# A change to a kernel

A Trainium2 kernel in raw Bass. Each change is traced through the code before it is run; then its result is given, and at the end why.

## The inputs

From the reference program:

~~~python
kernel_name = 'mk_decoder_preln_d1_seqx_r8_87e9a8'
~~~

The reference program's inputs, by name, type and shape:

~~~text
x: float32 [8, 128, 512]
ctx_4096: float32 [8, 128, 512]
L0_attn_Wqkv: float32 [512, 544]
L0_attn_Wo: float32 [512, 512]
L0_ffn_A_w: float32 [512, 512]
L0_ffn_B_w: float32 [512, 512]
L0_ffn_Wq_w: float32 [16, 512]
L0_ffn_keys: float32 [64, 16]
~~~

## The kernel

This version passes the check below. Parts that the changes do not touch are left out, as marked.

~~~python
from contextlib import ExitStack
import concourse.bass as bass
from concourse import mybir
F32 = mybir.dt.float32
F32R = mybir.dt.float32r
BF16 = mybir.dt.bfloat16
ALU = mybir.AluOpType
ACT = mybir.ActivationFunctionType
AX = mybir.AxisListType
NB, S, D = 8, 128, 512
NC = D // 128
HEADS, HD = 32, 16
HC = 128 // HD
EXPERTS, RANK, RDIM = 64, 8, 16
TAPS, TOPK = 9, 16
SCALING = 32.0 / TOPK
EPS = 1e-5
LOW = -3.0e38
# ... lines 19 to 28 stand in the diff
            return st.enter_context(nc.sbuf_tensor(name, shape, dt))
        def pb(name, dt=F32):
            return st.enter_context(nc.psum_tensor(name, [128, 512], dt))
# ... lines 32 to 49 stand in the diff
        maskt = sb("maskt", [128, 128], BF16)
        half_neg = sb("half_neg", [128, 1])
        stats1 = sb("stats1", [128, 6]); mv1 = sb("mv1", [128, 2]); ve1 = sb("ve1", [128, 1]); rstd1 = sb("rstd1", [128, 1])
# ... lines 53 to 107 stand in the diff
            body(1, 0, None)
            body(2, 1, 0)
            with eng.Fori(3, NB) as i:
                body(i, i - 1, i - 2)
            body(None, NB - 1, NB - 2)
            body(None, None, NB - 1)
        @block.sync
        def _(sp):
            sp.dma_start(x_all[:, 0, :], x[0]).then_inc(s["in_x0"], 16)
            sp.dma_start(mat[:, IDENT, :], mats[:, IDENT, :]).then_inc(s["in_ident"], 16)
            sp.dma_start(w_qkv[:, :, :], wqkv.rearrange("(k p) n -> p k n", p=128)).then_inc(s["in_wqkv"], 16)
            sp.dma_start(bmask[:, :], blockmask).then_inc(s["in_small"], 16)
            sp.dma_start(idb[:, :], identb).then_inc(s["in_small"], 16)
# ... lines 121 to 144 stand in the diff
            turns(sp, body)
            sp.wait_ge(s["out_done"], 16 * NB)
        @block.gpsimd
        def _(pool):
            pool.memset(half_neg[:, :], -0.5).then_inc(s["const_ready"], 1)
# ... lines 150 to 166 stand in the diff
            rstd(0, "mvr1", "vadd1", "rstdr1", mv1, ve1, rstd1)
            pool.wait_ge(s["in_wqkv"], 16)
            for j in range(HC):
                pool.tensor_copy(w_krep[:, :, j, :], w_qkv[:, :, HEADS * HD:HEADS * HD + HD]).then_inc(s["krep_ready"], 1)
            turns(pool, body)
        @block.scalar
        def _(act):
            def copy(dst, src):
                return act.activation(dst, src, ACT.Copy)
            def body(a, b, c):
                if a is not None:
                    act.wait_ge(s["xnT_ps"], a + 1)
                    freed(act, "kv_ps", a)
                    copy(xn_t[:, :, :], P[0][:, :]).then_inc(s["xnT_ready"], 1)
                if b is not None:
                    act.wait_ge(s["fctx_ps"], b * 4 + 1)
                    freed(act, "pe_ready", b)
                    copy(fv[:, :], P[5][:, :]).then_inc(s["fctx_ready"], 1)
                    act.wait_ge(s["fctx_ps"], b * 4 + 2)
# ... lines 186 to 198 stand in the diff
                    act.wait_ge(s["sc_ps"], c + 1)
                    copy(sc[:, :], P[6][:, 128:128 + EXPERTS]).then_inc(s["sc_ready"], 1)
                if b is not None:
                    freed(act, "po_ready", b)
                    act.wait_ge(s["fctx_ps"], b * 4 + 3)
                    copy(gv[:, :], P[5][:, :]).then_inc(s["fctx_ready"], 1)
# ... lines 205 to 207 left out
                if b is not None:
                    act.wait_ge(s["fctx_ps"], b * 4 + 4)
                    copy(gvx[:, :], P[5][:, :]).then_inc(s["fctx_ready"], 1)
                    act.wait_ge(s["corr_ps"], b + 1)
                    freed(act, "wtap_step", b * 3)
# ... lines 213 to 219 stand in the diff
                    for n in range(NC):
                        act.activation(ecorr[:, n, :], corr[:, n, :], ACT.Exp, bias=negtop[:, n:n + 1]).then_inc(s["ecorr_ready"], 1)
                for n, j in enumerate(JORDER):
                    if a is not None:
                        if n == 0:
                            freed(act, "pv_ps", a)
                        act.wait_ge(s["kl_ps"], a * 8 + n + 1)
                        act.activation(probs[:, j, :], P[n % 2][:, :], ACT.Exp).then_inc(s["exp_ready"], 1)
# ... lines 228 to 233 stand in the diff
            def moments(n, src, stats, mv, stat, mvr):
                dve.bn_stats(stats[:, :], src).then_inc(s[stat], 1)
                hold(dve, stat, n + 1)
                dve.bn_aggr(mv[:, :], stats[:, :]).then_inc(s[mvr], 1)
            def normalize(n, dst, src, mv, rs, rstdr, ready):
                dve.wait_ge(s[rstdr], n + 1)
# ... lines 240 to 246 stand in the diff
                dve.wait_ge(s["top_c"], c * 6 + 1)
                dve.tensor_scalar(negs[:, :], st8a[:, 0:1], -1.0, None, ALU.mult).then_inc(s["top_c"], 1)
                dve.match_replace(sc2[:, :], st8a[:, :], sc[:, :], LOW).then_inc(s["top_c"], 1)
                hold(dve, "top_c", c * 6 + 3)
                dve.max(st8b[:, :], sc2[:, :]).then_inc(s["top_c"], 1)
                hold(dve, "top_c", c * 6 + 4)
                dve.match_replace(sc3[:, :], st8b[:, :], sc2[:, :], LOW).then_inc(s["top_c"], 1)
                dve.wait_ge(s["top_c"], c * 6 + 5)
                dve.wait_ge(s["esc_ready"], c + 1)
                dve.scalar_tensor_tensor(out=gate[:, :], in0=sc3[:, :], scalar=PICKED, in1=esc[:, :], op0=ALU.is_lt,
                                         op1=ALU.mult).then_inc(s["top_c"], 1)
                dve.wait_ge(s["top_c"], c * 6 + 6)
                dve.tensor_reduce(gsum[:, :], gate[:, :], AX.X, ALU.add).then_inc(s["gate_step"], 1)
                dve.wait_ge(s["gate_step"], c * 3 + 1)
                dve.reciprocal(grec[:, :], gsum[:, :]).then_inc(s["gate_step"], 1)
                dve.wait_ge(s["gate_step"], c * 3 + 2)
                dve.tensor_scalar(gate2[:, :], gate[:, :], grec[:, :], SCALING, ALU.mult, ALU.mult).then_inc(s["gate_step"], 1)
                dve.wait_ge(s["gate_step"], c * 3 + 3)
                dve.wait_ge(s["z_ps"], c + 1)
                dve.tensor_tensor(zg[:, :].rearrange("p (e r) -> p e r", r=RANK), P[7][:, :].rearrange("p (e r) -> p e r", r=RANK),
                                  gate2[:, :].rearrange("p (e o) -> p e o", o=1).broadcast_to([128, EXPERTS, RANK]),
                                  ALU.mult).then_inc(s["zg_ready"], 1)
            def delays(b):
                hold(dve, "corr_ready", b + 1)
                for n in range(NC):
                    dve.max(top8[:, n, :], corr[:, n, :]).then_inc(s["top_a"], 1)
                dve.wait_ge(s["top_a"], b * 5 + 4)
                dve.tensor_scalar(negtop[:, :], top8[:, :, 0], -1.0, None, ALU.mult).then_inc(s["top_a"], 1)
                for n in range(NC):
                    dve.match_replace(corr2[:, n, :], top8[:, n, :], corr[:, n, :], LOW).then_inc(s["top_b"], 1)
                for n in range(NC):
                    hold(dve, "top_b", b * 13 + n + 1)
                    dve.max(next8[:, n, :], corr2[:, n, :]).then_inc(s["top_b"], 1)
                dve.wait_ge(s["top_b"], b * 13 + 8)
# ... lines 281 to 290 stand in the diff
                dve.wait_ge(s["wtap_step"], b * 3 + 2)
                dve.reciprocal(wrec[:, :], wsum[:, :]).then_inc(s["wtap_step"], 1)
                dve.wait_ge(s["wtap_step"], b * 3 + 3)
                dve.tensor_tensor(wtap[:, :, :], wtap[:, :, :], wrec[:, :].rearrange("p (n o) -> p n o", o=1).broadcast_to([128, NC, S]),
                                  ALU.mult).then_inc(s["wtap_ready"], 1)
            def body(a, b, c):
                if b is not None:
# ... lines 298 to 318 stand in the diff
                    hold(dve, "a_done", b + 1)
                    moments(b, x_all[:, b, :], stats2, mv2, "stat2", "mvr2")
                if a is not None:
                    row_max(a, 0)
# ... lines 323 to 333 stand in the diff
                    dve.tensor_scalar(nm_hi[:, :], P[2][0:HEADS, 0:S], -1.0, None, ALU.mult).then_inc(s["nmax_ready"], 1)
                    dve.wait_ge(s["nmax_ready"], a * 2 + 1)
                    dve.scalar_tensor_tensor(out=nm_lo[:, :], in0=P[2][0:HEADS, 0:S], scalar=-1.0, in1=nm_hi[:, :],
                                             op0=ALU.mult, op1=ALU.subtract).then_inc(s["nmax_ready"], 1)
                if b is not None:
                    dve.wait_ge(s["fq_ps"], b + 1)
# ... lines 340 to 347 stand in the diff
                    dve.wait_ge(s["xnT_ps"], a + 1)
                    normalize(a + 1, xn[:, :], x_all[:, a + 1, :], mv1, rstd1, "rstdr1", "xn_ready")
                if c is not None:
                    dve.wait_ge(s["ffn_ps"], c + 1)
# ... lines 352 to 359 stand in the diff
                    dve.tensor_tensor(po2[:, :], P[5][:, :], gvx[:, :], ALU.mult).then_inc(s["po_ready"], 1)
                    dve.wait_ge(s["inv_ps"], b + 1)
                    dve.tensor_tensor(x_all[:, b, :], x_all[:, b, :], P[4][:, :], ALU.add).then_inc(s["b_done"], 1)
                    hold(dve, "b_done", b + 1)
# ... lines 364 to 374 stand in the diff
        def _(pe):
            ident = mat[:, IDENT, :]
            def transposes(bank, src, signal):
# ... lines 378 to 393 stand in the diff
                ch, hf = n // 2, n % 2
                pe.matmul(P[n % 2][:, :], q_hi[:, ch, :], kb_hi[:, 4 * hf:4 * hf + 4, :], start=True, stop=False)
                pe.matmul(P[n % 2][:, :], idb[:, :], tab[:, ch, 4 * hf:4 * hf + 4, :], start=False, stop=True).then_inc(s["ql_ps"], 1)
# ... lines 397 to 412 stand in the diff
                    pe.wait_ge(s["xn_ready"], a + 1)
                    freed(pe, "exp_ready", a * 8)
# ... lines 415 to 425 stand in the diff
                    if first:
                        pe.wait_ge(s["in_wqkv"], 16)
                    pe.wait_ge(s["xnT_ready"], a + 1)
                    for n in range(NC):
                        for k in range(NC):
                            last = pe.matmul(P[1][:, n * S:(n + 1) * S], w_qkv[:, k, n * 128:(n + 1) * 128], xn_t[:, k, :],
                                             start=(k == 0), stop=(k == NC - 1))
                    last.then_inc(s["q_ps"], 1)
                    if first:
                        pe.wait_ge(s["krep_ready"], HC)
                    for k in range(NC):
                        pe.matmul(P[0][:, 0:S], w_krep[:, k, :, :], xn_t[:, k, :], start=(k == 0), stop=(k == NC - 1))
                    for k in range(NC):
                        last = pe.matmul(P[0][:, S:S + HD], xn_t[:, k, :], w_qkv[:, k, HEADS * HD + HD:], start=(k == 0), stop=(k == NC - 1))
                    last.then_inc(s["kv_ps"], 1)
# ... lines 441 to 453 stand in the diff
                if first:
                    pe.wait_ge(s["in_small"], 16 * 2)
                    pe.wait_ge(s["in_tab"], 16)
# ... lines 457 to 459 left out
                if c is not None:
                    pe.wait_ge(s["hT_ready"], c + 1)
                    for k in range(NC):
                        last = pe.matmul(P[6][0:RDIM, 0:S], w_rq[:, k, :], h_t[:, k, :], start=(k == 0), stop=(k == NC - 1))
                    last.then_inc(s["rq_ps"], 1)
                    freed(pe, "c_done", c)
                if a is not None:
# ... lines 467 to 473 stand in the diff
                            pe.wait_ge(s["rq_ready"], c + 1)
# ... lines 475 to 479 left out
                if b is not None:
                    context(b, GV, 2)
                    pe.wait_ge(s["qn_ready"], b + 1)
                    freed(pe, "b_done", b)
# ... lines 484 to 492 stand in the diff
                    for n in range(NC):
                        ch = slice(n * 128, (n + 1) * 128)
                        pe.matmul(P[4][:, ch], pr1[:, ch], mat[:, CR1, :], start=True, stop=False)
                        last = pe.matmul(P[4][:, ch], pr2[:, ch], mat[:, CR2, :], start=False, stop=True)
                    last.then_inc(s["corr_ps"], 1)
                if c is not None:
                    pe.wait_ge(s["zg_ready"], c + 1)
# ... lines 500 to 509 stand in the diff
                    if b is not None and n == WT_AT:
                        pe.wait_ge(s["wtap_ready"], b + 1)
                        transposes(4, wtap[:, :, :].rearrange("p n t -> p (n t)"), "wT_ps")
                    if b is not None and n == WT_AT + 1:
                        pe.wait_ge(s["wT_ready"], b + 1)
                        pe.matmul(P[4][:, :], mat[:, FWD, :], wtap_t[:, :], start=True, stop=True).then_inc(s["fw_ps"], 1)
                        pe.wait_ge(s["fctx_ready"], b * 4 + 4)
# ... lines 517 to 524 stand in the diff
                if a is not None:
# ... lines 526 to 528 left out
                    for half in range(2):
                        pe.wait_ge(s["exp_ready"], a * 8 + 4 * half + 4)
                        for bank, lhs in ((2, vpad), (3, onesp)):
                            for j in JORDER[4 * half:4 * half + 4]:
                                g = 32 * (j // 2)
                                last = pe.matmul(P[bank][g:g + 32, :], lhs[:, j % 2, :], probs[:, j, :], start=(half == 0), stop=(half == 1))
                    last.then_inc(s["pv_ps"], 1)
            pe.wait_ge(s["in_ident"], 16)
            turns(pe, body)
def _constants():
    import numpy as np
    L, hlf = S, S // 2
    t = np.arange(L)[:, None].astype(np.float64)
# ... lines 542 to 548 left out
    fv = fwd.copy()
# ... lines 550 to 558 left out
    cr1 = base1.copy()
    cr1[0] = 0.0
    cr2 = np.concatenate([se, -se], 0)
    cr2[0] = 1.0 / L
    cr2[hlf] = 0.0
    ei1 = base1.copy()
    ei1[0] = 1.0 / L
    ei2 = np.concatenate([-se, se], 0)
    ei2[0] = 0.0
    ei2[hlf] = 0.0
    co, so = 2 * np.cos(wo_.T * tt) / L, 2 * np.sin(wo_.T * tt) / L
    oi1 = np.concatenate([co, co], 0)
    oi2 = np.concatenate([-so, so], 0)
    mats = np.stack([fwd, fv, swap, gv, gvx, gwd, cr1, cr2, ei1 / 2, ei2 / 2, oi1 / 2, oi2 / 2, np.eye(L)], 1).astype(np.float32)
    bf = mybir.dt.np(BF16)
    slopes = ((2.0 ** (-2.0 ** (-(np.log2(HEADS) - 3)))) ** np.arange(1, HEADS + 1)).astype(np.float32)
    pos = np.arange(S)
# ... lines 576 to 594 stand in the diff
    import concourse.bacc as bacc
    from concourse.bass_utils import run_bass_kernel_spmd
    nc = bacc.Bacc("TRN2", target_bir_lowering=False, num_devices=1)
    arrays = {
        "x": x, "ctx": ctx_4096, "wqkv": L0_attn_Wqkv, "wo": L0_attn_Wo, "a_t": np.asarray(L0_ffn_A_w).T,
        "b_t": np.asarray(L0_ffn_B_w).T, "wq_t": np.asarray(L0_ffn_Wq_w).T, "keys_t": np.asarray(L0_ffn_keys).T,
        **_constants(),
    }
    arrays = {f"in_{n}": np.ascontiguousarray(v) for n, v in arrays.items()}
    args = [nc.dram_tensor(n, v.shape, mybir.dt.from_np(v.dtype), kind="ExternalInput").ap() for n, v in arrays.items()]
    out = nc.dram_tensor("out", (NB, S, D), F32, kind="ExternalOutput").ap()
    decoder_layer(nc, *args, out)
    r = run_bass_kernel_spmd(nc, [arrays], core_ids=[0])
    return r.results[0]["out"]
~~~

## The check

Each version is built for the chip and then run in the instruction-level simulator with its race detector on. The run must end, and the outputs must be finite and agree with the reference within bounds. A version can fail by a data race, a semaphore race, a deadlock, NaN or inf, wrong values, a read of memory that it has not written, or a refusal by the build. The simulator fills memory that was never written with NaN and refuses most reads of bytes that still belong to an earlier tile.

## Change 1, to the kernel above

~~~diff
--- before.py
+++ after.py
@@ -19,10 +19,13 @@
 PICKED = -1.0e38
 (FWD, FV, FVX, GV, GVX, GWD, CR1, CR2, EI1, EI2, OI1, OI2, IDENT) = range(13)
 NMATS = 13
-NCONST = 5
+NCONST = 4
 WT_AT = 4
+PAIRS = [(0, 0), (0, 1), (0, 2), (1, 0), (1, 1), (2, 0)]
+QROWS = len(PAIRS) * HD
+KROWS = QROWS + 5
 JORDER = [0, 2, 4, 6, 1, 3, 5, 7]
-def decoder_layer(nc, x, ctx_in, wqkv, wo, a_t, b_t, wq_t, keys_t, mats, table, rank_l, rank_r, blockmask, ones_pad, identb, causal, out):
+def decoder_layer(nc, x, ctx_in, wqkv, wo, a_t, b_t, wq_t, keys_t, mats, table, rank_l, rank_r, blockmask, parts, ones_pad, identb, causal, out):
     st = ExitStack()
     with st:
         def sb(name, shape, dt=F32):
@@ -32,18 +35,21 @@
         def sem(name):
             return st.enter_context(nc.semaphore(name))
         x_all = sb("x_all", [128, NB + 1, D])
-        ctx_all = sb("ctx_all", [128, NB, D])
+        ctx_raw = sb("ctx_raw", [128, D])
         mat = sb("mat", [128, NMATS, 128])
         w_qkv = sb("w_qkv", [128, NC, HEADS * HD + 2 * HD])
         w_krep = sb("w_krep", [128, NC, HC, HD])
-        w_o = sb("w_o", [128, NC, D])
-        w_a = sb("w_a", [128, NC, D])
-        w_b = sb("w_b", [128, NC, D])
+        stage = sb("stage", [128, NC, D])
+        w_o = [sb(f"w_o{h}", [128, NC, D], F32R) for h in range(2)]
+        w_a = [sb(f"w_a{h}", [128, NC, D], F32R) for h in range(2)]
+        w_b = [sb(f"w_b{h}", [128, NC, D], F32R) for h in range(2)]
+        mctx = [sb(f"mctx{h}", [128, 4, 128], F32R) for h in range(2)]
+        ctx_h = [sb(f"ctx_h{h}", [128, D], F32R) for h in range(2)]
         w_rq = sb("w_rq", [128, NC, RDIM])
         w_keys = sb("w_keys", [RDIM, EXPERTS])
         tab = sb("tab", [128, NC, HC, S], BF16)
         rank_lhs = sb("rank_lhs", [128, 128], BF16)
-        rank_rhs = sb("rank_rhs", [128, NC, HC, S], BF16)
+        part_mask = sb("part_mask", [128, 3])
         bmask = sb("bmask", [128, HC])
         onesp = sb("onesp", [128, 2, 32])
         idb = sb("idb", [128, 128], BF16)
@@ -53,55 +59,64 @@
         xn = sb("xn", [128, D])
         xn_t = sb("xn_t", [128, NC, S])
         q_hi = sb("q_hi", [128, NC, S], F32R)
-        q_lo = sb("q_lo", [128, NC, S], F32R)
+        q_part = [sb(f"q_part{n}", [128, NC * S], BF16) for n in range(3)]
+        q_rest = sb("q_rest", [128, NC * S])
         k_hi = sb("k_hi", [128, S], F32R)
-        k_lo = sb("k_lo", [128, S])
+        k_f = sb("k_f", [128, S])
+        k_part = [sb(f"k_part{n}", [128, S], BF16) for n in range(3)]
+        k_rest = sb("k_rest", [128, S])
+        k_stack = [sb(f"k_stack{n}", [128, S], BF16) for n in range(3)]
         kb_hi = sb("kb_hi", [128, HC, S], F32R)
-        kb_lo = sb("kb_lo", [128, HC, S], F32R)
+        q_stack = sb("q_stack", [KROWS, HC, NC, S], BF16)
         vpad = sb("vpad", [128, 2, 32])
-        rowmax = sb("rowmax", [128, HEADS])
+        rowmax = sb("rowmax", [128, HC, NC])
         nm_hi = sb("nm_hi", [HEADS, S], BF16)
         nm_lo = sb("nm_lo", [HEADS, S], BF16)
         probs = sb("probs", [128, HC, NC * S])
         rsum = sb("rsum", [128, D])
-        attn_t = sb("attn_t", [128, D])
+        attn_h = [sb(f"attn_h{h}", [128, D], F32R) for h in range(2)]
         stats2 = sb("stats2", [128, 6]); mv2 = sb("mv2", [128, 2]); ve2 = sb("ve2", [128, 1]); rstd2 = sb("rstd2", [128, 1])
         qn = sb("qn", [128, D])
         fv = sb("fv", [128, D]); fvx = sb("fvx", [128, D]); gv = sb("gv", [128, D]); gvx = sb("gvx", [128, D])
         pr1 = sb("pr1", [128, D]); pr2 = sb("pr2", [128, D])
-        corr = sb("corr", [128, NC, S]); corr2 = sb("corr2", [128, NC, S]); corr3 = sb("corr3", [128, NC, S])
+        corr = sb("corr", [128, NC, S]); corr2 = sb("corr2", [128, NC, S])
         top8 = sb("top8", [128, NC, 8]); next8 = sb("next8", [128, NC, 8]); ninth = sb("ninth", [128, NC, 8])
         negtop = sb("negtop", [128, NC])
         ecorr = sb("ecorr", [128, NC, S])
         wtap = sb("wtap", [128, NC, S]); wsum = sb("wsum", [128, NC]); wrec = sb("wrec", [128, NC])
         wtap_t = sb("wtap_t", [128, D])
-        pe1 = sb("pe1", [128, D]); pe2 = sb("pe2", [128, D]); po1 = sb("po1", [128, D]); po2 = sb("po2", [128, D])
+        po1 = sb("po1", [128, D]); po2 = sb("po2", [128, D])
         stats3 = sb("stats3", [128, 6]); mv3 = sb("mv3", [128, 2]); ve3 = sb("ve3", [128, 1]); rstd3 = sb("rstd3", [128, 1])
         hn = sb("hn", [128, D])
         h_t = sb("h_t", [128, NC, S])
+        h_h = [sb(f"h_h{h}", [128, NC, S], F32R) for h in range(2)]
         rq_t = sb("rq_t", [RDIM, S])
         sc = sb("sc", [128, EXPERTS]); sc2 = sb("sc2", [128, EXPERTS]); sc3 = sb("sc3", [128, EXPERTS])
         st8a = sb("st8a", [128, 8]); st8b = sb("st8b", [128, 8]); negs = sb("negs", [128, 1])
         esc = sb("esc", [128, EXPERTS]); gate = sb("gate", [128, EXPERTS]); gsum = sb("gsum", [128, 1]); grec = sb("grec", [128, 1])
         gate2 = sb("gate2", [128, EXPERTS])
         zg = sb("zg", [128, D])
-        zg_t = sb("zg_t", [128, NC, S])
+        zg_h = [sb(f"zg_h{h}", [128, NC, S], F32R) for h in range(2)]
+        q_dram = nc.dram_tensor("q_parts", (3, 128, NC * S), BF16).ap()
         P = [pb(f"bank{i}") for i in range(8)]
-        names = """held krep_ready in_ident in_ctx0 in_rank in_x0 in_x in_ctx in_mat in_wqkv in_wo in_wa in_wb in_wr in_small in_tab const_ready
-            stat1 mvr1 vadd1 rstdr1 xn_ready xnT_ps xnT_ready q_ps qhi_ready qlo_ready kv_ps khi_ready klo_ready kb_ready v_ready
+        names = """held krep_ready in_ident in_rank in_x0 in_x in_ctx in_mat in_wqkv in_wo in_wa in_wb in_wr in_small in_tab const_ready
+            stat1 mvr1 vadd1 rstdr1 xn_ready xnT_ps xnT_ready q_ps qhi_ready q1_ready qrest_ready q2_ready q3_ready kv_ps khi_ready kf_ready kstep kstack_ready kb_ready v_ready q_sent q_stacked attn_f attn_hi hT_hi hT_lo zgT_hi wsplit mctx_ready ctx_hi ctx_ready
             ql_ps ql_max maxT_ps nmax_ready rank_ready kl_ps exp_ready pv_ps rsum_ready attn_ready wo_ps a_done
             stat2 mvr2 vadd2 rstdr2 qn_ready fq_ps fctx_ps fctx_ready pr_ready corr_ps corr_ready top_a top_b ecorr_ready wtap_step wtap_ready
             wT_ps wT_ready fw_ps pe_ready fwo_ps po_ready inv_ps b_done
             stat3 mvr3 vadd3 rstdr3 hn_ready hT_ps hT_ready z_ps rq_ps rq_ready sc_ps sc_ready top_c esc_ready gate_step zg_ready zgT_ps zgT_ready
             ffn_ps c_done out_done""".split()
         s = {n: sem(n) for n in names}
-        def freed(eng, name, value):
-            if not isinstance(value, int) or value > 0:
-                eng.wait_ge(s[name], value)
         def hold(eng, name, value):
             eng.wait_ge(s[name], value)
             if not isinstance(value, int):
                 eng.sem_inc(s["held"], 1)
+        def freed(eng, name, value, alone=False):
+            if not isinstance(value, int) or value > 0:
+                if alone:
+                    hold(eng, name, value)
+                else:
+                    eng.wait_ge(s[name], value)
         block = st.enter_context(nc.Block())
         def turns(eng, body):
             body(0, None, None)
@@ -121,24 +136,36 @@
             sp.dma_start(tab[:, :, :, :], table).then_inc(s["in_tab"], 16)
             sp.dma_start(rank_lhs[:, :], rank_l).then_inc(s["in_rank"], 16)
             sp.dma_start(maskt[:, :], causal).then_inc(s["in_rank"], 16)
-            sp.wait_ge(s["const_ready"], NCONST)
-            sp.dma_start(rank_rhs[0:3, :, :, :], rank_r).then_inc(s["in_rank"], 16)
+            sp.dma_start(q_stack[QROWS:QROWS + 3, :, :, :], rank_r).then_inc(s["in_rank"], 16)
+            sp.dma_start(part_mask[:, :], parts).then_inc(s["in_rank"], 16)
             sp.dma_start(onesp[:, :, :], ones_pad).then_inc(s["in_rank"], 16)
             sp.dma_start(mat[:, 0:IDENT, :], mats[:, 0:IDENT, :]).then_inc(s["in_mat"], 16)
-            sp.dma_start(ctx_all[:, 0, :], ctx_in[0]).then_inc(s["in_ctx0"], 16)
-            sp.dma_start(w_o[:, :, :], wo.rearrange("(k p) n -> p k n", p=128)).then_inc(s["in_wo"], 16)
+            sp.dma_start(stage[:, :, :], wo.rearrange("(k p) n -> p k n", p=128)).then_inc(s["in_wo"], 16)
             sp.dma_start(x_all[:, 1:NB, :], x[1:NB].rearrange("b t d -> t b d")).then_inc(s["in_x"], 16)
-            sp.dma_start(ctx_all[:, 1:NB, :], ctx_in[1:NB].rearrange("b t d -> t b d")).then_inc(s["in_ctx"], 16)
             sp.dma_start(w_rq[:, :, :], wq_t.rearrange("(k p) n -> p k n", p=128)).then_inc(s["in_wr"], 16)
             sp.dma_start(w_keys[:, :], keys_t).then_inc(s["in_wr"], 16)
-            sp.dma_start(w_a[:, :, :], a_t.rearrange("(k p) n -> p k n", p=128)).then_inc(s["in_wa"], 16)
-            sp.dma_start(w_b[:, :, :], b_t.rearrange("(k p) n -> p k n", p=128)).then_inc(s["in_wb"], 16)
             def body(a, b, c):
                 if a is not None:
+                    freed(sp, "ctx_ready", a, alone=True)
+                    sp.dma_start(ctx_raw[:, :], ctx_in[bass.ds(a, 1)].rearrange("b t d -> (b t) d")).then_inc(s["in_ctx"], 16)
+                    if isinstance(a, int) and a == 1:
+                        sp.wait_ge(s["wsplit"], 4)
+                        sp.dma_start(stage[:, :, :], b_t.rearrange("(k p) n -> p k n", p=128)).then_inc(s["in_wb"], 16)
+                    freed(sp, "q_stacked", a * 96, alone=True)
+                    for n, ready in enumerate(("q1_ready", "q2_ready", "q3_ready")):
+                        hold(sp, ready, a + 1)
+                        sp.dma_start(q_dram[n], q_part[n][:, :]).then_inc(s["q_sent"], 16)
+                    freed(sp, "kl_ps", a * 8, alone=True)
+                    hold(sp, "q_sent", a * 48 + 48)
+                    for n, (qp, _) in enumerate(PAIRS):
+                        sp.dma_start(q_stack[n * HD:(n + 1) * HD, :, :, :], q_dram[qp].rearrange("(j d) n -> d j n", d=HD)
+                                     ).then_inc(s["q_stacked"], 16)
                     hold(sp, "nmax_ready", a * 2 + 2)
-                    freed(sp, "kl_ps", a * 8)
-                    sp.dma_start(rank_rhs[3:4, :, :, :], nm_hi[:, :]).then_inc(s["rank_ready"], 16)
-                    sp.dma_start(rank_rhs[4:5, :, :, :], nm_lo[:, :]).then_inc(s["rank_ready"], 16)
+                    sp.dma_start(q_stack[QROWS + 3:QROWS + 4, :, :, :], nm_hi[:, :]).then_inc(s["rank_ready"], 16)
+                    sp.dma_start(q_stack[QROWS + 4:QROWS + 5, :, :, :], nm_lo[:, :]).then_inc(s["rank_ready"], 16)
+                    if isinstance(a, int) and a == 0:
+                        sp.wait_ge(s["wsplit"], 2)
+                        sp.dma_start(stage[:, :, :], a_t.rearrange("(k p) n -> p k n", p=128)).then_inc(s["in_wa"], 16)
                 if c is not None:
                     hold(sp, "c_done", c + 1)
                     sp.dma_start(out[bass.ds(c, 1)].rearrange("b t d -> (b t) d"), x_all[:, c, :]).then_inc(s["out_done"], 16)
@@ -150,17 +177,30 @@
             pool.memset(ninth[:, :, :], LOW).then_inc(s["const_ready"], 1)
             pool.memset(vpad[:, :, :], 0.0).then_inc(s["const_ready"], 1)
             pool.memset(x_all[:, NB, :], 0.0).then_inc(s["const_ready"], 1)
-            pool.memset(rank_rhs[:, :, :, :], 0.0).then_inc(s["const_ready"], 1)
             def rstd(n, mvr, vadd, rstdr, mv, ve, rs):
                 hold(pool, mvr, n + 1)
                 pool.tensor_scalar(ve[:, :], mv[:, 1:2], EPS, None, ALU.add).then_inc(s[vadd], 1)
                 pool.wait_ge(s[vadd], n + 1)
                 pool.tensor_tensor(rs[:, :], ve[:, :], half_neg[:, :], ALU.pow).then_inc(s[rstdr], 1)
+            def split_context(n):
+                freed(pool, "fctx_ps", n * 4, alone=True)
+                hold(pool, "in_ctx", n * 16 + 16)
+                pool.tensor_copy(ctx_h[0][:, :], ctx_raw[:, :]).then_inc(s["ctx_hi"], 1)
+                pool.wait_ge(s["ctx_hi"], n + 1)
+                pool.tensor_tensor(ctx_h[1][:, :], ctx_raw[:, :], ctx_h[0][:, :].bitcast(F32), ALU.subtract).then_inc(s["ctx_ready"], 1)
             def body(a, b, c):
+                if a is not None:
+                    pool.wait_ge(s["qrest_ready"], a + 1)
+                    freed(pool, "q_sent", a * 48, alone=True)
+                    pool.tensor_copy(q_part[1][:, :], q_rest[:, :]).then_inc(s["q2_ready"], 1)
+                    pool.wait_ge(s["q2_ready"], a + 1)
+                    pool.tensor_tensor(q_part[2][:, :], q_rest[:, :], q_part[1][:, :], ALU.subtract).then_inc(s["q3_ready"], 1)
                 if b is not None:
                     rstd(b, "mvr2", "vadd2", "rstdr2", mv2, ve2, rstd2)
                 if a is not None:
                     rstd(a + 1, "mvr1", "vadd1", "rstdr1", mv1, ve1, rstd1)
+                if a is not None:
+                    split_context(a)
                 if b is not None:
                     rstd(b, "mvr3", "vadd3", "rstdr3", mv3, ve3, rstd3)
             pool.wait_ge(s["const_ready"], NCONST)
@@ -186,13 +226,22 @@
                     copy(fvx[:, :], P[5][:, :]).then_inc(s["fctx_ready"], 1)
                 if a is not None:
                     act.wait_ge(s["q_ps"], a + 1)
-                    freed(act, "kl_ps", a * 8)
+                    freed(act, "q_sent", a * 48)
+                    act.activation(q_part[0][:, :], P[1][:, :], ACT.Copy, scale=HD ** -0.5).then_inc(s["q1_ready"], 1)
                     act.activation(q_hi[:, :, :], P[1][:, :], ACT.Copy, scale=HD ** -0.5).then_inc(s["qhi_ready"], 1)
                     act.wait_ge(s["kv_ps"], a + 1)
+                    copy(k_f[:, :], P[0][:, 0:S]).then_inc(s["kf_ready"], 1)
                     copy(k_hi[:, :], P[0][:, 0:S]).then_inc(s["khi_ready"], 1)
+                if isinstance(a, int) and a == 1:
+                    act.wait_ge(s["in_wa"], 16)
+                    copy(w_a[0][:, :, :], stage[:, :, :]).then_inc(s["wsplit"], 1)
+                if b is not None:
+                    act.wait_ge(s["attn_f"], b + 1)
+                    copy(attn_h[0][:, :], rsum[:, :]).then_inc(s["attn_hi"], 1)
                 if c is not None:
                     act.wait_ge(s["hT_ps"], c + 1)
                     freed(act, "z_ps", c)
+                    copy(h_h[0][:, :, :], P[6][:, :]).then_inc(s["hT_hi"], 1)
                     copy(h_t[:, :, :], P[6][:, :]).then_inc(s["hT_ready"], 1)
                     act.wait_ge(s["rq_ps"], c + 1)
                     copy(rq_t[:, :], P[6][0:RDIM, 0:S]).then_inc(s["rq_ready"], 1)
@@ -213,7 +262,7 @@
                     copy(corr[:, :, :], P[4][:, :]).then_inc(s["corr_ready"], 1)
                 if c is not None:
                     act.wait_ge(s["zgT_ps"], c + 1)
-                    copy(zg_t[:, :, :], P[6][:, :]).then_inc(s["zgT_ready"], 1)
+                    copy(zg_h[0][:, :, :], P[6][:, :]).then_inc(s["zgT_hi"], 1)
                 if b is not None:
                     act.wait_ge(s["top_a"], b * 5 + 5)
                     act.wait_ge(s["corr_ready"], b + 1)
@@ -228,6 +277,14 @@
                     if b is not None and n == WT_AT:
                         act.wait_ge(s["wT_ps"], b + 1)
                         copy(wtap_t[:, :], P[4][:, :]).then_inc(s["wT_ready"], 1)
+                if isinstance(a, int) and a == 0:
+                    act.wait_ge(s["in_mat"], 16)
+                    copy(mctx[0][:, :, :], mat[:, FV:FV + 4, :]).then_inc(s["mctx_ready"], 1)
+                    act.wait_ge(s["in_wo"], 16)
+                    copy(w_o[0][:, :, :], stage[:, :, :]).then_inc(s["wsplit"], 1)
+                if isinstance(a, int) and a == 1:
+                    act.wait_ge(s["in_wb"], 16)
+                    copy(w_b[0][:, :, :], stage[:, :, :]).then_inc(s["wsplit"], 1)
             turns(act, body)
         @block.vector
         def _(dve):
@@ -240,7 +297,7 @@
                 dve.tensor_scalar(dst, src, mv[:, 0:1], rs[:, 0:1], ALU.subtract, ALU.mult).then_inc(s[ready], 1)
             def row_max(a, n):
                 dve.wait_ge(s["ql_ps"], a * 8 + n + 1)
-                dve.tensor_reduce(rowmax[:, 4 * n:4 * n + 4], P[n % 2][:, :].rearrange("p (j k) -> p j k", k=S), AX.X, ALU.max).then_inc(s["ql_max"], 1)
+                dve.tensor_reduce(rowmax[:, 4 * (n % 2):4 * (n % 2) + 4, n // 2], P[n % 2][:, :].rearrange("p (j k) -> p j k", k=S), AX.X, ALU.max).then_inc(s["ql_max"], 1)
             def router(c):
                 hold(dve, "sc_ready", c + 1)
                 dve.max(st8a[:, :], sc[:, :]).then_inc(s["top_c"], 1)
@@ -281,10 +338,10 @@
                 dve.tensor_copy(ninth[:, :, 0], next8[:, :, 0]).then_inc(s["top_b"], 1)
                 hold(dve, "top_b", b * 13 + 9)
                 for n in range(NC):
-                    dve.match_replace(corr3[:, n, :], ninth[:, n, :], corr2[:, n, :], LOW).then_inc(s["top_b"], 1)
+                    dve.match_replace(corr2[:, n, :], ninth[:, n, :], corr2[:, n, :], LOW).then_inc(s["top_b"], 1)
                 dve.wait_ge(s["top_b"], b * 13 + 13)
                 dve.wait_ge(s["ecorr_ready"], b * 4 + 4)
-                dve.scalar_tensor_tensor(out=wtap[:, :, :], in0=corr3[:, :, :], scalar=PICKED, in1=ecorr[:, :, :],
+                dve.scalar_tensor_tensor(out=wtap[:, :, :], in0=corr2[:, :, :], scalar=PICKED, in1=ecorr[:, :, :],
                                          op0=ALU.is_lt, op1=ALU.mult).then_inc(s["wtap_step"], 1)
                 dve.wait_ge(s["wtap_step"], b * 3 + 1)
                 dve.tensor_reduce(wsum[:, :], wtap[:, :, :], AX.X, ALU.add).then_inc(s["wtap_step"], 1)
@@ -298,21 +355,40 @@
                     dve.wait_ge(s["pv_ps"], b + 1)
                     dve.reciprocal(rsum[:, :], P[3][:, :]).then_inc(s["rsum_ready"], 1)
                     dve.wait_ge(s["rsum_ready"], b + 1)
-                    dve.tensor_tensor(attn_t[:, :], P[2][:, :], rsum[:, :], ALU.mult).then_inc(s["attn_ready"], 1)
-                if a is not None:
+                    dve.tensor_tensor(rsum[:, :], P[2][:, :], rsum[:, :], ALU.mult).then_inc(s["attn_f"], 1)
+                if a is not None:
+                    dve.wait_ge(s["q1_ready"], a + 1)
                     dve.wait_ge(s["qhi_ready"], a + 1)
-                    dve.scalar_tensor_tensor(out=q_lo[:, :, :], in0=P[1][:, :].rearrange("p (c t) -> p c t", c=NC), scalar=HD ** -0.5,
-                                             in1=q_hi[:, :, :].bitcast(F32), op0=ALU.mult, op1=ALU.subtract).then_inc(s["qlo_ready"], 1)
+                    freed(dve, "q3_ready", a)
+                    dve.scalar_tensor_tensor(out=q_rest[:, :], in0=P[1][:, :], scalar=HD ** -0.5, in1=q_part[0][:, :],
+                                             op0=ALU.mult, op1=ALU.subtract).then_inc(s["qrest_ready"], 1)
                     dve.wait_ge(s["khi_ready"], a + 1)
-                    dve.tensor_tensor(k_lo[:, :], P[0][:, 0:S], k_hi[:, :].bitcast(F32), ALU.subtract).then_inc(s["klo_ready"], 1)
                     for par in range(2):
                         dve.tensor_copy(vpad[:, par, HD * par:HD * par + HD], P[0][:, S:S + HD]).then_inc(s["v_ready"], 1)
-                    mask_b = bmask[:, :].rearrange("p (j o) -> p j o", o=1).broadcast_to([128, HC, S])
                     dve.tensor_tensor(kb_hi[:, :, :], k_hi[:, :].bitcast(F32).rearrange("p (o t) -> p o t", o=1).broadcast_to([128, HC, S]),
-                                      mask_b, ALU.mult).then_inc(s["kb_ready"], 1)
-                    dve.wait_ge(s["klo_ready"], a + 1)
-                    dve.tensor_tensor(kb_lo[:, :, :], k_lo[:, :].rearrange("p (o t) -> p o t", o=1).broadcast_to([128, HC, S]),
-                                      mask_b, ALU.mult).then_inc(s["kb_ready"], 1)
+                                      bmask[:, :].rearrange("p (j o) -> p j o", o=1).broadcast_to([128, HC, S]),
+                                      ALU.mult).then_inc(s["kb_ready"], 1)
+                if b is not None:
+                    dve.wait_ge(s["attn_hi"], b + 1)
+                    dve.tensor_tensor(attn_h[1][:, :], rsum[:, :], attn_h[0][:, :].bitcast(F32), ALU.subtract).then_inc(s["attn_ready"], 1)
+                if a is not None:
+                    dve.tensor_copy(k_part[0][:, :], k_f[:, :]).then_inc(s["kstep"], 1)
+                    dve.wait_ge(s["kstep"], a * 6 + 1)
+                    dve.tensor_tensor(k_rest[:, :], k_f[:, :], k_part[0][:, :], ALU.subtract).then_inc(s["kstep"], 1)
+                    dve.scalar_tensor_tensor(out=k_stack[0][:, :], in0=k_part[0][:, :], scalar=part_mask[:, 0:1], in1=rank_lhs[:, :],
+                                             op0=ALU.mult, op1=ALU.add).then_inc(s["kstep"], 1)
+                    dve.wait_ge(s["kstep"], a * 6 + 2)
+                    dve.tensor_copy(k_part[1][:, :], k_rest[:, :]).then_inc(s["kstep"], 1)
+                    dve.wait_ge(s["kstep"], a * 6 + 4)
+                    dve.tensor_tensor(k_part[2][:, :], k_rest[:, :], k_part[1][:, :], ALU.subtract).then_inc(s["kstep"], 1)
+                    dve.scalar_tensor_tensor(out=k_stack[1][:, :], in0=k_part[1][:, :], scalar=part_mask[:, 1:2], in1=k_stack[0][:, :],
+                                             op0=ALU.mult, op1=ALU.add).then_inc(s["kstep"], 1)
+                    dve.wait_ge(s["kstep"], a * 6 + 6)
+                    dve.scalar_tensor_tensor(out=k_stack[2][:, :], in0=k_part[2][:, :], scalar=part_mask[:, 2:3], in1=k_stack[1][:, :],
+                                             op0=ALU.mult, op1=ALU.add).then_inc(s["kstack_ready"], 1)
+                if isinstance(a, int) and a == 1:
+                    dve.wait_ge(s["wsplit"], 3)
+                    dve.tensor_tensor(w_a[1][:, :, :], stage[:, :, :], w_a[0][:, :, :].bitcast(F32), ALU.subtract).then_inc(s["wsplit"], 1)
                 if b is not None:
                     dve.wait_ge(s["wo_ps"], b + 1)
                     dve.tensor_tensor(x_all[:, b, :], x_all[:, b, :], P[3][:, :], ALU.add).then_inc(s["a_done"], 1)
@@ -323,11 +399,14 @@
                     row_max(a, 1)
                 if b is not None:
                     normalize(b, qn[:, :], x_all[:, b, :], mv2, rstd2, "rstdr2", "qn_ready")
+                if c is not None:
+                    dve.wait_ge(s["hT_ready"], c + 1)
+                    freed(dve, "z_ps", c)
+                    dve.tensor_tensor(h_h[1][:, :, :], P[6][:, :].rearrange("p (c t) -> p c t", c=NC), h_h[0][:, :, :].bitcast(F32),
+                                      ALU.subtract).then_inc(s["hT_lo"], 1)
                 if a is not None:
                     for n in range(2, 8):
                         row_max(a, n)
-                if c is not None:
-                    router(c)
                 if a is not None:
                     dve.wait_ge(s["maxT_ps"], a + 1)
                     freed(dve, "rank_ready", a * 32)
@@ -340,8 +419,14 @@
                     dve.wait_ge(s["fctx_ready"], b * 4 + 2)
                     dve.tensor_tensor(pr1[:, :], P[4][:, :], fv[:, :], ALU.mult)
                     dve.tensor_tensor(pr2[:, :], P[4][:, :], fvx[:, :], ALU.mult).then_inc(s["pr_ready"], 1)
+                if c is not None:
+                    router(c)
                 if a is not None:
                     moments(a + 1, x_all[:, a + 1, :], stats1, mv1, "stat1", "mvr1")
+                if c is not None:
+                    dve.wait_ge(s["zgT_hi"], c + 1)
+                    dve.tensor_tensor(zg_h[1][:, :, :], P[6][:, :].rearrange("p (c t) -> p c t", c=NC), zg_h[0][:, :, :].bitcast(F32),
+                                      ALU.subtract).then_inc(s["zgT_ready"], 1)
                 if b is not None:
                     delays(b)
                 if a is not None:
@@ -352,8 +437,8 @@
                     dve.tensor_tensor(x_all[:, c, :], x_all[:, c, :], P[7][:, :], ALU.add).then_inc(s["c_done"], 1)
                 if b is not None:
                     dve.wait_ge(s["fw_ps"], b + 1)
-                    dve.tensor_tensor(pe1[:, :], P[4][:, :], fv[:, :], ALU.mult)
-                    dve.tensor_tensor(pe2[:, :], P[4][:, :], fvx[:, :], ALU.mult).then_inc(s["pe_ready"], 1)
+                    dve.tensor_tensor(pr1[:, :], P[4][:, :], fv[:, :], ALU.mult)
+                    dve.tensor_tensor(pr2[:, :], P[4][:, :], fvx[:, :], ALU.mult).then_inc(s["pe_ready"], 1)
                     dve.wait_ge(s["fwo_ps"], b + 1)
                     dve.wait_ge(s["fctx_ready"], b * 4 + 4)
                     dve.tensor_tensor(po1[:, :], P[5][:, :], gv[:, :], ALU.mult)
@@ -364,11 +449,20 @@
                     moments(b, x_all[:, b, :], stats3, mv3, "stat3", "mvr3")
                     freed(dve, "hT_ps", b)
                     normalize(b, hn[:, :], x_all[:, b, :], mv3, rstd3, "rstdr3", "hn_ready")
+                if isinstance(a, int) and a == 0:
+                    dve.wait_ge(s["mctx_ready"], 1)
+                    dve.tensor_tensor(mctx[1][:, :, :], mat[:, FV:FV + 4, :], mctx[0][:, :, :].bitcast(F32), ALU.subtract).then_inc(s["mctx_ready"], 1)
+                    dve.wait_ge(s["wsplit"], 1)
+                    dve.tensor_tensor(w_o[1][:, :, :], stage[:, :, :], w_o[0][:, :, :].bitcast(F32), ALU.subtract).then_inc(s["wsplit"], 1)
+                if isinstance(a, int) and a == 1:
+                    dve.wait_ge(s["wsplit"], 5)
+                    dve.tensor_tensor(w_b[1][:, :, :], stage[:, :, :], w_b[0][:, :, :].bitcast(F32), ALU.subtract).then_inc(s["wsplit"], 1)
             dve.wait_ge(s["in_x0"], 16)
             moments(0, x_all[:, 0, :], stats1, mv1, "stat1", "mvr1")
             normalize(0, xn[:, :], x_all[:, 0, :], mv1, rstd1, "rstdr1", "xn_ready")
             dve.wait_ge(s["const_ready"], NCONST)
             dve.wait_ge(s["in_small"], 16 * 2)
+            dve.wait_ge(s["in_rank"], 16 * 5)
             dve.wait_ge(s["in_x"], 16)
             turns(dve, body)
         @block.tensor
@@ -378,16 +472,20 @@
                 for n in range(NC):
                     last = pe.transpose(P[bank][:, n * 128:(n + 1) * 128], src[:, n * 128:(n + 1) * 128], ident)
                 last.then_inc(s[signal], 1)
+            def halves(acc, lhs, rhs, start, stop):
+                pe.matmul(acc, lhs[0], rhs[1], start=start, stop=False)
+                pe.matmul(acc, lhs[1], rhs[0], start=False, stop=False)
+                return pe.matmul(acc, lhs[0], rhs[0], start=False, stop=stop)
             def context(b, slot, n):
                 if n:
                     pe.wait_ge(s["fctx_ready"], b * 4 + n)
                 else:
                     freed(pe, "po_ready", b)
-                pe.matmul(P[5][:, :], mat[:, slot, :], ctx_all[:, b, :], start=True, stop=True).then_inc(s["fctx_ps"], 1)
+                halves(P[5][:, :], [m[:, slot - FV, :] for m in mctx], [r[:, :] for r in ctx_h], True, True).then_inc(s["fctx_ps"], 1)
             def scores_by_query(a, n):
                 if n == 0:
-                    pe.wait_ge(s["kb_ready"], a * 2 + 1)
-                    pe.wait_ge(s["qlo_ready"], a + 1)
+                    pe.wait_ge(s["kb_ready"], a + 1)
+                    pe.wait_ge(s["qrest_ready"], a + 1)
                     pe.wait_ge(s["v_ready"], a * 2 + 2)
                 if n >= 2:
                     pe.wait_ge(s["ql_max"], a * 8 + n - 1)
@@ -397,16 +495,14 @@
             def scores_by_key(a, n):
                 j = JORDER[n]
                 if n == 0:
-                    pe.wait_ge(s["kb_ready"], a * 2 + 2)
+                    pe.wait_ge(s["kstack_ready"], a + 1)
+                    pe.wait_ge(s["q_stacked"], a * 96 + 96)
                     pe.wait_ge(s["rank_ready"], a * 32 + 32)
                 if n >= 2:
                     pe.wait_ge(s["exp_ready"], a * 8 + n - 1)
-                pe.matmul(P[n % 2][:, :], kb_hi[:, j, :], q_hi[:, :, :], start=True, stop=False)
-                pe.matmul(P[n % 2][:, :], kb_lo[:, j, :], q_hi[:, :, :], start=False, stop=False)
-                pe.matmul(P[n % 2][:, :], kb_hi[:, j, :], q_lo[:, :, :], start=False, stop=False)
                 pe.matmul(P[n % 2][:, :], maskt[:, :], idb[:, :].rearrange("p (o t) -> p o t", o=1).broadcast_to([128, NC, S]),
-                          start=False, stop=False)
-                pe.matmul(P[n % 2][:, :], rank_lhs[:, :], rank_rhs[:, :, j, :], start=False, stop=True).then_inc(s["kl_ps"], 1)
+                          start=True, stop=False)
+                pe.matmul(P[n % 2][:, :], k_stack[2][0:KROWS, :], q_stack[:, j, :, :], start=False, stop=True).then_inc(s["kl_ps"], 1)
             def body(a, b, c):
                 first = isinstance(a, int) and a == 0
                 if a is not None:
@@ -415,11 +511,10 @@
                     transposes(0, xn[:, :], "xnT_ps")
                 if isinstance(b, int) and b == 0:
                     pe.wait_ge(s["in_mat"], 16)
-                    pe.wait_ge(s["in_ctx0"], 16)
-                    pe.wait_ge(s["in_wo"], 16)
-                if isinstance(b, int) and b == 1:
-                    pe.wait_ge(s["in_ctx"], 16)
-                if b is not None:
+                    pe.wait_ge(s["mctx_ready"], 2)
+                    pe.wait_ge(s["wsplit"], 2)
+                if b is not None:
+                    pe.wait_ge(s["ctx_ready"], b + 1)
                     context(b, FV, 0)
                     context(b, FVX, 1)
                 if a is not None:
@@ -441,13 +536,12 @@
                 if b is not None:
                     pe.wait_ge(s["attn_ready"], b + 1)
                     for k in range(NC):
-                        last = pe.matmul(P[3][:, :], attn_t[:, k * 128:(k + 1) * 128], w_o[:, k, :], start=(k == 0), stop=(k == NC - 1))
+                        last = halves(P[3][:, :], [m[:, k * 128:(k + 1) * 128] for m in attn_h], [w[:, k, :] for w in w_o], k == 0, k == NC - 1)
                     last.then_inc(s["wo_ps"], 1)
                 if c is not None:
                     if isinstance(c, int) and c == 0:
                         pe.wait_ge(s["in_wr"], 32)
-                        pe.wait_ge(s["in_wa"], 16)
-                        pe.wait_ge(s["in_wb"], 16)
+                        pe.wait_ge(s["wsplit"], 6)
                     pe.wait_ge(s["hn_ready"], c + 1)
                     freed(pe, "zgT_ready", c)
                     transposes(6, hn[:, :], "hT_ps")
@@ -467,7 +561,9 @@
                     scores_by_query(a, 2)
                 for k in range(NC):
                     if c is not None:
-                        last = pe.matmul(P[7][:, :], h_t[:, k, :], w_a[:, k, :], start=(k == 0), stop=(k == NC - 1))
+                        if k == 0:
+                            pe.wait_ge(s["hT_lo"], c + 1)
+                        last = halves(P[7][:, :], [m[:, k, :] for m in h_h], [w[:, k, :] for w in w_a], k == 0, k == NC - 1)
                         if k == NC - 1:
                             last.then_inc(s["z_ps"], 1)
                         if k == 1:
@@ -484,9 +580,9 @@
                     pe.matmul(P[4][:, :], mat[:, FWD, :], qn[:, :], start=True, stop=True).then_inc(s["fq_ps"], 1)
                 if a is not None:
                     if b is not None:
-                        pe.wait_ge(s["attn_ready"], b + 1)
+                        pe.wait_ge(s["attn_f"], b + 1)
                     pe.wait_ge(s["ql_max"], a * 8 + 8)
-                    pe.transpose(P[2][0:HEADS, 0:S], rowmax[:, :], ident).then_inc(s["maxT_ps"], 1)
+                    pe.transpose(P[2][0:HEADS, 0:S], rowmax[:, :, :].rearrange("p j c -> p (j c)"), ident).then_inc(s["maxT_ps"], 1)
                 if b is not None:
                     context(b, GVX, 3)
                     pe.wait_ge(s["pr_ready"], b + 1)
@@ -500,10 +596,10 @@
                     transposes(6, zg[:, :], "zgT_ps")
                     pe.wait_ge(s["zgT_ready"], c + 1)
                     for k in range(NC):
-                        last = pe.matmul(P[7][:, :], zg_t[:, k, :], w_b[:, k, :], start=(k == 0), stop=(k == NC - 1))
+                        last = halves(P[7][:, :], [m[:, k, :] for m in zg_h], [w[:, k, :] for w in w_b], k == 0, k == NC - 1)
                     last.then_inc(s["ffn_ps"], 1)
                 if first:
-                    pe.wait_ge(s["in_rank"], 16 * 4)
+                    pe.wait_ge(s["in_rank"], 16 * 5)
                 for n in range(8):
                     if a is not None:
                         scores_by_key(a, n)
@@ -517,8 +613,8 @@
                         pe.matmul(P[5][:, :], mat[:, GWD, :], wtap_t[:, :], start=True, stop=True).then_inc(s["fwo_ps"], 1)
                 if b is not None:
                     pe.wait_ge(s["pe_ready"], b + 1)
-                    pe.matmul(P[4][:, :], mat[:, EI1, :], pe1[:, :], start=True, stop=False)
-                    pe.matmul(P[4][:, :], mat[:, EI2, :], pe2[:, :], start=False, stop=False)
+                    pe.matmul(P[4][:, :], mat[:, EI1, :], pr1[:, :], start=True, stop=False)
+                    pe.matmul(P[4][:, :], mat[:, EI2, :], pr2[:, :], start=False, stop=False)
                     pe.wait_ge(s["po_ready"], b + 1)
                     pe.matmul(P[4][:, :], mat[:, OI1, :], po1[:, :], start=False, stop=False)
                     pe.matmul(P[4][:, :], mat[:, OI2, :], po2[:, :], start=False, stop=True).then_inc(s["inv_ps"], 1)
@@ -576,19 +672,22 @@
     table = slopes.reshape(1, NC, HC, 1) * pos.reshape(1, 1, 1, S).astype(np.float32)
     table = np.where(pos.reshape(1, 1, 1, S) > pos.reshape(S, 1, 1, 1), np.float32(-1e30), table).astype(bf)
     rank_l = np.zeros((128, 128), bf)
-    rank_l[0:3] = pos.astype(bf)
-    rank_l[3:5] = 1.0
-    rank_r = np.zeros((3, NC, HC, S), bf)
+    rank_l[QROWS:QROWS + 3] = pos.astype(bf)
+    rank_l[QROWS + 3:QROWS + 5] = 1.0
+    rank_r = np.zeros((3, HC, NC, S), bf)
     rest = slopes.copy()
     for n in range(3):
         part = rest.astype(bf)
-        rank_r[n] = part.reshape(NC, HC, 1)
+        rank_r[n] = part.reshape(NC, HC, 1).transpose(1, 0, 2)
         rest = rest - part.astype(np.float32)
     blockmask = (np.arange(128)[:, None] // HD == np.arange(HC)[None, :]).astype(np.float32)
+    parts = np.zeros((128, 3), np.float32)
+    for n, (_, kp) in enumerate(PAIRS):
+        parts[n * HD:(n + 1) * HD, kp] = 1.0
     ones_pad = np.zeros((128, 2, 32), np.float32)
     ones_pad[:, 0, :HD] = 1.0
     ones_pad[:, 1, HD:] = 1.0
-    return {"mats": mats, "table": table, "rank_l": rank_l, "rank_r": rank_r, "blockmask": blockmask, "ones_pad": ones_pad,
+    return {"mats": mats, "table": table, "rank_l": rank_l, "rank_r": rank_r, "blockmask": blockmask, "parts": parts, "ones_pad": ones_pad,
             "identb": np.eye(128).astype(bf), "causal": np.where(pos[None, :] > pos[:, None], np.float32(-1e30), np.float32(0)).astype(bf)}
 def kernel(x, ctx_4096, L0_attn_Wqkv, L0_attn_Wo, L0_ffn_A_w, L0_ffn_B_w, L0_ffn_Wq_w, L0_ffn_keys):
     import numpy as np
~~~

### Trace

1. The hunks in order.
- Constants: NCONST 5 to 4, PAIRS, QROWS = 96, KROWS = 101, and a new argument `parts`.
- Buffers: ctx_raw, stage, the F32R pairs w_o/w_a/w_b/mctx/ctx_h/attn_h/h_h/zg_h, q_part, q_rest, k_f, k_part, k_stack, q_stack and DRAM q_dram. corr3, pe1/pe2, rank_rhs, q_lo, kb_lo, ctx_all and attn_t go. New semaphores; `freed` gains `alone`.
- SP: q_stack rank rows, part_mask, staged weights, per-turn ctx_raw, q parts to DRAM and back.
- Pool: q_part[1] and q_part[2], split_context; one memset goes.
- ACT: q_part[0], k_f, high halves of w_a, attn, hT, zgT, mctx, w_o, w_b.
- DVE: rowmax layout, in-place corr2, in-place rsum, q_rest, the k_stack chain, low halves (two read P[6]), router moved later, pr1/pr2 reused.
- PE: `halves` products, stacked key scores, new waits.
- Host: rank rows moved, `parts` built.

2. Does it fit? Bytes per partition:
- x_all 18432, ctx_raw 2048, mat 6656, w_qkv 8704, w_krep 2048, stage 8192, six weight halves 49152, mctx 4096, ctx_h 4096: 103424.
- w_rq, w_keys, tab, rank_lhs, masks, onesp, idb, maskt, half_neg and the first statistics bring 113240.
- xn, xn_t, q_hi, q_part, q_rest, the k buffers, kb_hi, q_stack, vpad, rowmax and nm bring 140760.
- probs, rsum, attn_h, stats2, qn, fv to gvx, pr, corr, corr2, top8/next8/ninth and negtop bring 182160.
- ecorr, wtap, wtap_t, po, stats3, hn, h_t and h_h bring 200664; the router buffers, zg and zg_h bring 208932.
The Trainium skill, on its SBUF page, leaves about 208 KiB = 212992 usable. That leaves about 4,000 bytes, so small padding still fits.

3. Staging of weights. w_o loads into stage; ACT raises wsplit to 1 and DVE to 2 at the end of body 0. SP waits `wsplit, 2` before a_t. In turn 1 ACT makes it 3, DVE waits 3 and makes it 4. SP waits 4 before b_t; ACT makes 5, DVE waits 5 and makes 6. PE waits 6 at c = 0. Each value has one producer, and stage is reloaded only after both readers. SP's wait for 4 in turn 1 precedes its q transfers, but the w_a split needs only turn 0's q_sent = 48, so no cycle forms.

4. Query parts. For a = 0, ACT writes q_part[0], then q_hi; DVE waits q1_ready and qhi_ready and writes q_rest; Pool writes parts 1 and 2. SP sends three DMAs, and `hold(sp, "q_sent", a * 48 + 48)` demands all of them before the six reads back. For a = 1, rewriting q_dram waits q_stacked 96, and ACT and Pool wait q_sent 48. q_stack rows 0-95 wait kl_ps 8, and PE waits q_stacked 192 and rank_ready 64. Rows 96-98 come from in_rank, rows 99-100 from nm_hi/nm_lo: all 101 rows are written. In_rank totals five DMAs, and both readers wait 80.

5. Key stack. kstep within a turn: copy 1, rest 2, stack0 3, copy 4, part2 5, stack1 6, then kstack_ready. The waits at 1, 2, 4 and 6 cover every read-after-write. A later rewrite follows DVE's wait on pv_ps, which is past every kl product. rank_lhs holds zeros outside rows 96-100, so the adds merge cleanly. Rowmax [j, c] flattened gives row j*4+c, matching q_stack's (j, c, t) order.

6. Context. Pool waits in_ctx 16(n+1) and fctx_ps 4n; SP reloads ctx_raw after ctx_ready a. In turn 1 Pool's split(1) needs fctx_ps 4, issued by PE in that turn before anything that needs split(1). It closes.

7. Attention halves. DVE overwrites rsum with the product, attn_f lets ACT round it, and DVE waits attn_hi. PE's maxT transpose into P[2] now waits attn_f, the last reader of P[2]. ACT's next attn_h[0] follows DVE's wo_ps wait through attn_f.

8. Bank 6, the h halves. PE transposes hn into P[6] and raises hT_ps. ACT reads P[6] twice: hT_hi, then `copy(h_t[:, :, :], P[6][:, :]).then_inc(s["hT_ready"], 1)`. DVE has a new third read: `dve.tensor_tensor(h_h[1][:, :, :], P[6][:, :]...)`, issued after `dve.wait_ge(s["hT_ready"], c + 1)`, raising hT_lo. Who writes P[6] next? PE: `pe.wait_ge(s["hT_ready"], c + 1)` and then `pe.matmul(P[6][0:RDIM, 0:S], w_rq[:, k, :], ...)`. That wait is met by ACT's copy alone.

9. Does another wait order the rq product after the DVE read? The only PE wait on hT_lo is `if k == 0: pe.wait_ge(s["hT_lo"], c + 1)` in the z loop, which PE reaches after the rq matmuls. Lines 457 to 459 are left out, but they are unchanged and so cannot name hT_lo, a new semaphore. At c = 0 in body(2, 1, 0), hT_ready becomes 1; both engines are released by the same increment. The rq product writes partitions 0-15, columns 0-127 of bank 6 while DVE reads all of bank 6. Before its read DVE also has row_max(a, 1), qn's normalize and rstd2 to pass, so it may well come after the overwrite. The PSUM page of the Trainium skill calls a TensorE write and a VectorE read of one bank and quadrant a collision. ACT's rq_t read of P[6] after rq_ps is a second unordered partner, and two readers on two engines also collide.

10. The zg halves by contrast: PE waits zgT_ready, which DVE now raises after its P[6] read, and the next hn transposes wait zgT_ready c. This one is closed.

11. The rest. In-place match_replace on corr2 waits top_b before and b*13+13 after. The pr1/pr2 rewrite waits fw_ps, after corr_ps's products on PE; the next turn's rewrite follows inv_ps. The moved router needs sc_ready, which PE and ACT produce without it; maxT, fq and pr do not need the router. No cycle appears. Operands of the new products are F32R with F32R and BF16 with BF16, and each DVE instruction has at most one PSUM input.

12. Weighing: the build should fit and no cycle shows. From the first c turn, DVE's low half of h reads bank 6 with nothing between it and PE's rq matmul. Wrong values would be a consequence, but the race detector should meet the unordered pair first. The forecast is a data race on bank 6.

Verdict before the run: it fails with a data race (chance of passing: 4 in 100).

### Result

The version failed with a data race.

~~~text
PsumBankConflict: PSUM bank conflict (core 0): DVE READ(bank6) and the earlier PE WRITE(bank6) both use PSUM bank 6, partitions 0-31, and nothing orders them: the earlier instruction is PE instruction #255 and engine DVE is only synchronized with PE instructions through #251.
Prior Instruction I-1706 :  PE Matmult out=[dt.float32@bank6_set:[[512, 16], [1, 128]]] in=[dt.float32@h_t_set+384:[[512, 128], [1, 128]], dt.float32@w_rq_set+48:[[64, 128], [1, 16]]] start_tensor_calc=False stop_tensor_calc=True tile_size=(128, 32) tile_position=(0, 0)  update:S[rq_ps]++1
Current Instruction I-857 : DVE TensorTensor wait:S[hT_ready]>=1 out=[dt.float32r@h_h1_set:[[512, 128], [1, 512]]] in=[dt.float32@bank6_set:[[512, 128], [1, 512]], dt.float32@h_h0_set:[[512, 128], [1, 512]]] op=AluOpType.subtract  update:S[hT_lo]++1
~~~

## Trying a fix

Steps 8 and 9 found it: PE #255, I-1706, is the rq product into bank 6; DVE's I-857 waits only hT_ready>=1, and DVE knows PE only through #251. PE must wait hT_lo before that product.

~~~diff
--- before.py
+++ after.py
@@ -554,4 +554,5 @@
                 if c is not None:
                     pe.wait_ge(s["hT_ready"], c + 1)
+                    pe.wait_ge(s["hT_lo"], c + 1)
                     for k in range(NC):
                         last = pe.matmul(P[6][0:RDIM, 0:S], w_rq[:, k, :], h_t[:, k, :], start=(k == 0), stop=(k == NC - 1))
~~~

hT_lo rises after DVE's read of bank 6, so the rq product and ACT's later rq_t read both follow it. The new risk is a cycle: DVE reaches that read after row_max(a, 1), so PE must issue query scores 0 and 1 first. The left-out lines 457 to 459 likely do so, since score 2 is printed just after the rq product. No space or count changes. A later fault may still have been hidden. Chance of passing: 85 in 100.

The patched version passed the check.

The run confirms that waiting for `hT_lo` orders bank 6 and closes no cycle; the patched version was not run on a chip. The patch cures the fault, but gives up the overlap of the rq product with DVE's work up to the subtraction, `row_max` included. The old wait at `k == 0` is now redundant. "PE must wait hT_lo before that product" is too strong: the rule asks for order, and this wait is one way. The forecast guessed at lines 457 to 459.

## Why change 1 failed

The PSUM page of the Trainium skill decides the case: accesses by two engines to one bank and quadrant must be kept apart by a semaphore. Before the change only ACT read the transposed h from the bank, and its semaphore rose with that copy, so PE's wait covered every reader.

A chip would be harmed: overlapping accesses raise `PSUM_COLLISION` and return wrong read data. A late DVE read would also take rq values in place of h.

The trace in hindsight. Steps 8 and 9 decided it and hold. Step 9 relied on left-out lines 457 to 459. Being unchanged, they cannot name the new semaphore, and the message rules out an order through another one.

Step 9's second pair, ACT's `rq_t` read against the DVE read, is not in the message. The patched version orders it too, because ACT waits for the rq product, which now follows the DVE read.

To carry over. When a change adds another engine's read of a PSUM bank, check that every access by a different engine to the same bank and quadrant is ordered before or after that read. For the next writer, a wait only for the semaphore that released the reader does not give that order.
